# A change to a kernel

A Trainium2 kernel in raw Bass. Each change is traced through the code before it is run; then its result is given, and at the end why.

## The inputs

The reference program's inputs, by name, type and shape:

~~~text
L0_attn_x: float32 [8, 256, 128]
L0_attn_norm_weight: float32 [128]
L0_attn_Wk: float32 [64, 128]
L0_attn_Wv: float32 [128, 128]
L0_attn_Wq: float32 [64, 128]
L0_attn_eta: float32 [64]
L0_attn_Wout: float32 [128, 128]
L0_ffn_Wqkv: float32 [6, 128, 3072]
L0_ffn_q_scale: float32 [6, 64]
L0_ffn_k_scale: float32 [6, 64]
L0_ffn_Wo: float32 [6, 1024, 128]
L0_ffn_ln_g: float32 [6, 128]
L0_ffn_ln_b: float32 [6, 128]
L0_ffn_W1: float32 [6, 128, 682]
L0_ffn_b1: float32 [6, 682]
L0_ffn_W2: float32 [6, 341, 128]
L0_ffn_b2: float32 [6, 128]
~~~

## The kernel

This version passes the check below. Parts that the changes do not touch are left out, as marked.

~~~python
from contextlib import ExitStack
import numpy as np
import concourse.bass as bass
from concourse import mybir
from concourse.alu_op_type import AluOpType as ALU
ACT = mybir.ActivationFunctionType
AX = mybir.AxisListType
F32 = mybir.dt.float32
F32R = mybir.dt.float32r
BF16 = mybir.dt.bfloat16
BATCH, SEQ, DIM = 8, 256, 128
LAYERS, HEADS, HEAD_DIM, WINDOW = 6, 16, 64, 32
INNER = HEADS * HEAD_DIM
PAIRS = HEADS // 2
UNITS = PAIRS // 2
FFN = int(DIM * 4 * 2 / 3)
CHUNKS = [(0, 128), (128, 128), (256, FFN - 256)]
TOKENS = BATCH * SEQ
WINDOWS = SEQ // WINDOW
MASKED = -1e30
NORM_FLOOR = 1e-24
LN_SHIFT = 2.0 ** 20
SMALLS = 13
EPS = 1e-5
def tables():
# ... lines 26 to 47 left out
    mask = np.tile(mask.transpose(1, 0, 2)[:, :, None, :], (1, 1, 4, 1))
# ... lines 49 to 68 left out
MEM = 64
STEPS = 16
STEPS1 = STEPS + 1
MEM_SIZE = MEM * DIM
EPS_RMS, ETA_MIN = 1e-6, 1e-6
MEM_COLS = 2 * MEM + 2 * DIM + 2
GRAM = 2 * STEPS1 + STEPS
# ... lines 76 to 82 left out
CONST_COLS = SEQUENCE0 + BATCH
class Count:
    def __init__(self, layer, stack):
        self.layer, self.stack = layer, stack
    def __call__(self, per, b, k):
        return self.layer * (per * BATCH) + (per * (BATCH * LAYERS * self.stack + b + 2) + k + 1)
    def x(self, b):
        return self.layer * BATCH + (BATCH * (LAYERS + 1) * self.stack + b + 1)
def build(nc, xT, w_qk, w_v, w_o, w_1, w_2, smalls, mem_w, consts, maskc, out, stacks=2, layers=LAYERS):
    x2 = nc.dram_tensor("x2", (DIM, TOKENS), F32, kind="Internal").ap()
    ctx = ExitStack()
    with ctx:
        def sb(name, shape, dt=F32):
            return ctx.enter_context(nc.sbuf_tensor(name, shape, dt))
        def ps(name, cols):
            return ctx.enter_context(nc.psum_tensor(name, [128, cols], F32))
        def sem(name):
            return ctx.enter_context(nc.semaphore(name))
# ... lines 101 to 122 left out
        def sb(name, shape, dt=F32):
            return ctx2.enter_context(nc.sbuf_tensor(name, shape, dt))
# ... lines 125 to 167 left out
        bank_c = ps("bank_c", 512)
        bank_r = ps("bank_r", 512)
# ... lines 170 to 173 left out
        c_full, r_full = sem("c_full"), sem("r_full")
# ... lines 175 to 184 left out
        wvl_done, sum_done = sem("wvl_done"), sem("sum_done")
# ... lines 186 to 191 left out
        xl_done = sem("xl_done")
# ... lines 193 to 195 left out
        wl_done, rots_done = sem("wl_done"), sem("rots_done")
# ... lines 197 to 203 left out
        def chunk_buffers():
            alloc = ExitStack()
            def sb(name, shape):
                return alloc.enter_context(nc.sbuf_tensor(name, shape, F32))
# ... lines 208 to 231 left out
        NCH = SEQ // STEPS
# ... lines 233 to 244 left out
        ROOTS = 2 * STEPS
        GP0 = BATCH * STEPS
        SUMS0 = GP0 + STEPS * STEPS1
        ALL_X = BATCH * (layers + 1)
        class Chunk:
            def __init__(self, it, p):
                self.it, self.p = it, p
            def __call__(self, per, k, ahead=0):
                return self.it * (2 * per) + (per * (self.p + ahead + 2) + k + 1)
# ... lines 254 to 258 left out
            def gram(done):
                sp.wait_ge(gram_done, done(1, 0))
                for b in range(BATCH):
                    sp.dma_start(g.gram_b[b:b + 1, done.p, :, :], g.gram_s[:, GRAM * b:GRAM * b + GRAM]).then_inc(gram_in, 16)
# ... lines 263 to 272 left out
        def mid_pe(pe):
# ... lines 274 to 276 left out
            for c in range(4):
                cols = slice(512 * c, 512 * c + 512)
                pe.wait_ge(mv, 8 * c + 1)
                pe.matmul(bank_c[:, :], mean_w, g.x1[:, cols], start=True, stop=True).then_inc(mp, 1)
                for k_ in (1, 4):
                    pe.wait_ge(ma, 9 * c + k_)
                    pe.matmul(bank_c[:, :], mean_w, g.msq[:, :], start=True, stop=True).then_inc(mp, 1)
                pe.wait_ge(mv, 8 * c + 4)
                pe.matmul(bank_r[0:64, :], wk_T, g.yn[:, cols], start=True, stop=True).then_inc(mp, 1)
                pe.matmul(bank_t[0:64, :], wq_T, g.yn[:, cols], start=True, stop=True).then_inc(mp, 1)
                pe.matmul(bank_m[:, :], wv_T, g.yn[:, cols], start=True, stop=True).then_inc(mp, 1)
# ... lines 288 to 306 left out
            with pe.Fori(0, NCH // 2) as it:
                for p in range(2):
# ... lines 309 to 336 left out
                    pe.matmul(bank_c[0:64, 272:272 + BATCH], g.ones8[:, :], g.diag[:, :], start=True, stop=True)
                    pe.transpose(bank_c[0:STEPS1, 256:256 + BATCH], g.cf[:, :], ident[0:BATCH, 0:BATCH]).then_inc(cf_full, 1)
                    pe.wait_ge(scaled_done2, done(1, 0))
                    pe.wait_ge(rows_done, done(2, 1))
# ... lines 341 to 346 left out
            for c in range(4):
# ... lines 348 to 354 left out
                if c:
                    pe.wait_ge(fin_dve, 2 * c)
                pe.matmul(bank_r[:, :], wout_T, g.mem_T[:, :], start=True, stop=True).then_inc(fin_pe, 1)
        def mid_act(act):
            for s, per in ((rows_done, 2), (gram_done, 1), (gp_done, 1), (root_done, ROOTS)):
                act.sem_inc(s, 2 * per)
            act.preload_act_table_set("natural_log_exp_and_others")
            for c in range(4):
                cols = slice(512 * c, 512 * c + 512)
                for r in range(2):
                    act.wait_ge(mv, 8 * c + 2 + r)
                    act.activation(g.msq[:, :], x[:, cols], ACT.Square).then_inc(ma, 1)
                    act.wait_ge(mp, 6 * c + 2 + r)
                    act.activation(g.mlog[:, :], bank_c[:, :], ACT.Ln, bias=(eps, eps_rms)[r]).then_inc(ma, 1)
                    act.wait_ge(ma, 9 * c + 3 * r + 2)
                    if r:
# ... lines 371 to 400 left out
            with act.Fori(0, NCH // 2) as it:
                for p in range(2):
                    done = Chunk(it, p)
                    act.wait_ge(gp_full, done(1, 0))
                    act.activation(g.gp_s[:, :], bank_r[0:STEPS1, 0:BATCH * STEPS], ACT.Copy).then_inc(gp_done, 1)
                    for i in range(STEPS):
                        act.wait_ge(want_root, done(ROOTS, 2 * i))
# ... lines 408 to 412 left out
            for c in range(4):
                act.wait_ge(fin_pe, 2 * c + 1)
                if c:
                    act.wait_ge(fin_pe, 2 * c)
                act.activation(g.mem_T[:, :], bank_c[:, :], ACT.Copy).then_inc(fin_act, 1)
        def mid_pool(pool):
            for s, per in ((prep_in, 3), (coef_done, 1)):
# ... lines 420 to 422 left out
            PER = 12
# ... lines 424 to 426 left out
                def step(ins):
                    ins.then_inc(coef_step, 1)
                    n[0] += 1
                    pool.wait_ge(coef_step, base + n[0])
# ... lines 431 to 463 left out
        def mid_dve(dve):
            for s, per in ((want_root, ROOTS), (yt_done, 1), (ysq_done, 2), (by_step_done, 1), (cf_done, 2), (scaled_done2, 1), (m_done, 1)):
                dve.sem_inc(s, 2 * per)
            for c in range(4):
# ... lines 468 to 473 left out
                dve.wait_ge(mv, 8 * c + 1)
                dve.tensor_tensor(x[:, cols], g.x1[:, cols], bank_c[:, :], ALU.subtract).then_inc(mv, 1)
                dve.wait_ge(ma, 9 * c + 3)
                dve.wait_ge(mv, 8 * c + 2)
# ... lines 478 to 509 left out
            def chunk(done, base):
                p, n = done.p, [0]
                def step(ins):
                    ins.then_inc(dve_step, 1)
                    n[0] += 1
                    return n[0]
                def need(k):
                    dve.wait_ge(dve_step, base + k)
                def stt(out, in0, scalar, in1, op0, op1):
                    return dve.scalar_tensor_tensor(out=out, in0=in0, scalar=scalar, in1=in1, op0=op0, op1=op1)
                dve.wait_ge(y_full, done(1, 0))
                dve.tensor_copy(g.yt[:, :, :], bank_c[:, 0:2 * STEPS * BATCH].rearrange("p (b j) -> p b j", b=BATCH)).then_inc(yt_done, 1)
                dve.wait_ge(yt_done, done(1, 0))
                dve.tensor_tensor(g.ysq[:, 0, :, :], g.yt[:, :, 0:STEPS], g.yt[:, :, 0:STEPS], ALU.mult).then_inc(ysq_done, 1)
# ... lines 524 to 598 left out
            for c in range(4):
                cols = slice(512 * c, 512 * c + 512)
                dve.wait_ge(fin_pe, 2 * c + 2)
                dve.tensor_tensor(x[:, cols], x[:, cols], bank_r[:, :], ALU.add).then_inc(fin_dve, 1)
                dve.wait_ge(fin_dve, 2 * c + 1)
                dve.tensor_tensor(x[:, cols], x[:, cols], g.x1[:, cols], ALU.add).then_inc(fin_dve, 1)
        block = ctx.enter_context(nc.Block())
        def layer_of(layer, stack):
            return layer + LAYERS * stack
        VALUE_COPIES = (8, 8, 7, 7)
        def roles(b, last):
            nxt = b + 1 if b + 1 < BATCH or not last else None
            return nxt, b >= 0 and (b < BATCH or not last), b - 1 if b >= 1 else None
        @block.sync
        def _(sp):
# ... lines 614 to 619 left out
            for stack in range(stacks):
                if stack:
                    mid_sp(sp)
                def project_weights(layer, n, c):
                    if not isinstance(n, int) or n + c:
                        sp.wait_ge(wl_done, n * UNITS + c)
                    sp.dma_start(raw[:, c % 2, :], w_qk[layer, :, c * INNER:(c + 1) * INNER]).then_inc(raw_in[c % 2], 16)
                    if c == 1:
                        if not isinstance(n, int) or n:
                            sp.wait_ge(wvl_done, n)
                        sp.dma_start(wv_next[:, :], w_v[layer]).then_inc(wv_in, 16)
                        if not isinstance(n, int) or n:
                            sp.wait_ge(rots_done, n * 4)
                        sp.dma_start(qk_scales[:, :], smalls[layer, :, 0:4]).then_inc(scales_in, 16)
                def ffn_weights(layer, done):
                    sp.wait_ge(f_full, done(7, -1, 0))
                    sp.dma_start(wo[:, :, :], w_o[layer].rearrange("(c p) n -> p c n", p=128)).then_inc(wo_in, 16)
                    sp.wait_ge(f_full, done(7, -1, 5))
                    sp.dma_start(w1[:, :], w_1[layer]).then_inc(w1_in, 16)
                    sp.wait_ge(f_full, done(7, -1, 6))
                    sp.dma_start(w2[:, 0:2, :], w_2[layer, 0:256, :].rearrange("(c p) n -> p c n", p=128)).then_inc(w2_in, 16)
                    sp.dma_start(w2[0:FFN - 256, 2, :], w_2[layer, 256:FFN, :]).then_inc(w2_in, 16)
                    sp.wait_ge(x_ready, done.x(7))
                    sp.dma_start(small[:, :], smalls[layer, :, 4:]).then_inc(small_in, 16)
# ... lines 644 to 656 left out
                def slots(layer, streams, last):
                    done = Count(layer, stack)
                    nth = layer_of(layer, stack)
                    for b in streams:
                        nxt, _, _ = roles(b, last)
                        for i in range(4):
                            if b == 1 and i == 0:
                                ffn_weights(layer, done)
                            if not last and (b, i) in NEXT_WEIGHTS:
                                project_weights(layer + 1, nth + 1, NEXT_WEIGHTS[b, i])
                            if nxt is not None:
                                place_values(nxt, i, done)
                NEXT_WEIGHTS = {(2, 0): 0, (2, 1): 1, (6, 1): 2, (6, 2): 3}
# ... lines 670 to 688 left out
        def _(pe):
# ... lines 690 to 693 left out
            pe.wait_ge(setup, 6)
            def project(done, b, u, kind, which, bank, full):
                p = b % 2
                n = 2 * u + kind
                if kind == 0:
                    if which == 0:
                        pe.wait_ge(rq_done, done(4, b, u - 1))
                    else:
                        pe.wait_ge(kn_done, done(4, b, u - 1))
                else:
                    pe.wait_ge(prod_done, done(16, b, 4 * u + which))
                    if which == 0:
                        pe.wait_ge(sq_done, done(8, b, 2 * u))
                for a in range(2):
                    at = u * INNER + ((2 * kind + which) * 2 + a) * 128
                    w = slice(at, at + 128)
                    dst = bank[:, a * SEQ:(a + 1) * SEQ]
                    pe.matmul(dst, wh[:, w], xh[:, p, :], start=True, stop=False)
                    pe.matmul(dst, wl[:, w], xh[:, p, :], start=False, stop=False)
                    last = pe.matmul(dst, wh[:, w], xl[:, p, :], start=False, stop=True)
                last.then_inc(full, 1)
            def values(done, b, m, before):
                p, (j, e) = b % 2, divmod(m, 2)
                before()
                t, w = slice(128 * j, 128 * j + 128), slice(512 * e, 512 * e + 512)
                pe.matmul(bank_m[:, :], xh[:, p, t], wvh[:, w], start=True, stop=False)
                pe.matmul(bank_m[:, :], xh[:, p, t], wvl[:, w], start=False, stop=False)
                pe.matmul(bank_m[:, :], xl[:, p, t], wvh[:, w], start=False, stop=True).then_inc(v_full, 1)
            def norms(done, b, u):
                pe.wait_ge(sq_done, done(8, b, 2 * u + 1))
                pe.wait_ge(o_done, done(4, b - 1, u - 1))
                for a in range(2):
                    for kind in range(2):
                        last = pe.matmul(bank_o[32 * kind:32 * kind + 32, SEQ:2 * SEQ], head_sum[:, a, :], sq[:, kind, a, :],
                                         start=(a == 0), stop=(a == 1))
                last.then_inc(nsum_full, 1)
            def spread_norms(done, b, u):
                pe.wait_ge(rnorml_done, done(4, b, u))
                pe.wait_ge(prod_done, done(16, b, 4 * u + 3))
                for a in range(2):
                    pe.matmul(bank_r[:, a * SEQ:(a + 1) * SEQ], spread[32:64, a, :], rnormh[32:64, :], start=True, stop=False)
                    last = pe.matmul(bank_r[:, a * SEQ:(a + 1) * SEQ], spread[32:64, a, :], rnorml[32:64, :],
                                     start=False, stop=True)
                last.then_inc(spread_full, 1)
                for j in range(2):
                    last = pe.transpose(bank_c[:, SEQ + 32 * j:SEQ + 32 * j + 32], rnorm[0:32, 128 * j:128 * j + 128],
                                        ident[0:32, 0:32])
                last.then_inc(rqt_full, 1)
            def scores(done, b, i):
                p, j, oct_ = b % 2, i // 2, i % 2
                half = 256 * (i % 2)
                pe.wait_ge(kn_done, done(4, b, 2 * oct_ + 1))
                pe.wait_ge(qadd_done, done(4, b, 2 * oct_ + 1))
                pe.wait_ge(diff_done, done(4, b, i - 2))
                for e in range(2):
                    pe.matmul(bank_s[:, 512 * e + half:512 * e + half + 256], identb[:, :], mask[:, j, :],
                              start=True, stop=False, skip_group_check=True)
                for c in range(4):
                    for g in range(4):
                        t = 128 * j + WINDOW * g
                        lo = 0 if t == 0 else WINDOW
                        n = WINDOW + lo
                        for e in range(2):
                            rows = slice(64 * e, 64 * e + 64)
                            s0 = 512 * e + half + 64 * c + WINDOW - lo
                            last = pe.matmul(bank_s[32 * g:32 * g + 32, s0:s0 + n],
                                             q[rows, p, 4 * oct_ + c, t:t + WINDOW], k[rows, p, 4 * oct_ + c, t - lo:t + WINDOW],
                                             start=False, stop=True, skip_group_check=True)
                last.then_inc(s_full, 1)
            def probs_T(done, b, i):
                pe.wait_ge(prob_done, done(4, b, i))
                pe.wait_ge(ot_done, done(4, b, i - 1))
                for c in range(4):
                    last = pe.transpose(bank_t[:, 128 * c:128 * c + 128], prob[:, i % 2, 128 * c:128 * c + 128], ident)
                last.then_inc(pt_full, 1)
# ... lines 769 to 785 left out
            def out_T(done, b, i):
                pe.wait_ge(o_done, done(4, b, i))
                pe.wait_ge(pt_done, done(4, b, i))
                for c in range(4):
                    last = pe.transpose(bank_t[:, 128 * c:128 * c + 128], o[:, i % 2, 128 * c:128 * c + 128], ident)
                last.then_inc(ot_full, 1)
            def ffn(done, b, step, before):
                before()
                if step == 0:
                    pe.wait_ge(ot_done, done(4, b, 3))
                    for c in range(PAIRS):
                        last = pe.matmul(bank_m[:, 0:SEQ], wo[:, c, :], oT[:, c, :], start=(c == 0), stop=(c == PAIRS - 1))
                elif step in (1, 2):
                    if step == 1:
                        pe.wait_ge(fs_done, done(2, b, 1))
                    else:
                        pe.wait_ge(fq_done, done(1, b, 0))
                    last = pe.matmul(bank_m[:, 0:SEQ], mean_w, (fs if step == 1 else fq)[:, :], start=True, stop=True)
                elif step < 6:
                    c0, n = CHUNKS[step - 3]
                    if step == 3:
                        pe.wait_ge(fn_done, done(1, b, 0))
                    pe.matmul(bank_m[0:n, 0:SEQ], w1[:, c0:c0 + n], fn[:, :], start=True, stop=True)
                    last = pe.matmul(bank_m[0:n, SEQ:2 * SEQ], w1[:, FFN + c0:FFN + c0 + n], fn[:, :], start=True, stop=True)
                else:
                    pe.wait_ge(hid_done, done(3, b, 2))
                    for c, (_, n) in enumerate(CHUNKS):
                        last = pe.matmul(bank_m[:, 0:SEQ], w2[0:n, c, :], hid[0:n, c, :], start=(c == 0), stop=(c == 2))
                last.then_inc(f_full, 1)
            for stack in range(stacks):
                if stack:
                    mid_pe(pe)
                for c in range(TOKENS // 512):
                    for h in range(2):
# ... lines 820 to 827 left out
                        else:
                            pe.wait_ge(pro_act, (stack * 4 + c) * 3 + 1)
                            src = sq[:, 0, :, :].rearrange("p a t -> p (a t)")
                        pe.matmul(bank_c[:, :], mean_w, src, start=True, stop=True).then_inc(pro_pe, 1)
                pe.wait_ge(pro_dve, (stack * 4 + 4) * 2)
                pe.wait_ge(setup, 6 + 3 * stack)
                def slots(layer, streams, last):
                    done = Count(layer, stack)
                    nth = layer_of(layer, stack)
                    used = {"m": None}
                    def m_free():
                        if used["m"] is None:
                            pe.wait_ge(x_ready, done.x(7))
                            if streams[0] == 1:
                                pe.wait_ge(v_done, done(4, 1, 3))
                        else:
                            pe.wait_ge(*used["m"])
                    def V(b, w):
                        values(done, b, w, m_free)
                        used["m"] = (v_done, done(4, b, w))
                    def F(b, step):
                        ffn(done, b, step, m_free)
                        used["m"] = [(x1_done, done(1, b, 0)), (fc_done, done(1, b, 0)), (fl_done, done(1, b, 0)),
                                     (hid_done, done(3, b, 0)), (hid_done, done(3, b, 1)), (hid_done, done(3, b, 2)),
                                     (x_ready, done.x(b + BATCH))][step]
                    for b in streams:
                        nxt, att, prev = roles(b, last)
                        for i in range(4):
                            if att:
                                scores(done, b, i)
                            if prev is not None and i > 0:
                                if prev == 0 and i == 2:
                                    pe.wait_ge(w1_in, nth * 16 + 16)
                                F(prev, [None, 1, 3, 5][i])
                            if nxt is not None:
                                if i == 0:
                                    pe.wait_ge(xl_done, done(1, nxt, 0))
                                if nxt % BATCH == 0:
                                    pe.wait_ge(wl_done, (nth + nxt // BATCH) * UNITS + i + 2)
                                project(done, nxt, i, 0, 0, bank_c, c_full)
                                project(done, nxt, i, 0, 1, bank_r, r_full)
                            if att and i:
                                out_T(done, b, i - 1)
                            elif i == 0 and prev is not None:
                                out_T(done, prev, 3)
                            if nxt is not None:
                                if nxt % BATCH == 0 and i == 0:
                                    pe.wait_ge(wvl_done, nth + nxt // BATCH + 1)
                                V(nxt, i)
                                project(done, nxt, i, 1, 0, bank_c, c_full)
                                project(done, nxt, i, 1, 1, bank_r, r_full)
                            if att:
                                probs_T(done, b, i)
                            if nxt is not None:
                                norms(done, nxt, i)
                            if prev is not None:
                                if prev == 0 and i == 0:
                                    pe.wait_ge(wo_in, nth * 16 + 16)
                                if prev == 0 and i == 3:
                                    pe.wait_ge(w2_in, nth * 32 + 32)
                                F(prev, [0, 2, 4, 6][i])
                            if att:
                                attend(done, b, i, nxt is not None)
                            if nxt is not None:
                                spread_norms(done, nxt, i)
                slots(0, range(-1, 1), False)
                if layers > 1:
                    with pe.Fori(0, layers - 1) as layer:
                        slots(layer, range(1, BATCH + 1), False)
                slots(layers - 1, range(1, BATCH + 1), True)
        @block.scalar
        def _(act):
            for s, per in ((sq_done, 8), (log_done, 4), (rnorm_done, 4), (v_done, 4), (prob_done, 4), (pt_done, 4),
                           (ot_done, 4), (xh_done, 1), (fq_done, 1), (fl_done, 1), (fr_done, 1), (gelu_done, 3)):
                act.sem_inc(s, 2 * per)
            act.wait_ge(const_in, 32)
            act.preload_act_table_set("natural_log_exp_and_others")
            for stack in range(stacks):
                if stack:
                    mid_act(act)
                for c in range(TOKENS // 512):
# ... lines 909 to 912 left out
                    act.wait_ge(pro_pe, at * 2 + 2)
                    act.activation(diff[:, 0, :], bank_c[:, :], ACT.Ln, bias=eps).then_inc(pro_act, 1)
                    act.wait_ge(pro_act, at * 3 + 2)
                    act.activation(diff[:, 1, :], diff[:, 0, :], ACT.Exp, scale=-0.5).then_inc(pro_act, 1)
                def slots(layer, streams, last):
                    done = Count(layer, stack)
                    nth = layer_of(layer, stack)
                    def to_xh(b):
                        act.wait_ge(xs_done, done(2, b, 1))
                        act.wait_ge(r_full, done(8, b - 2, 7))
                        act.wait_ge(v_full, done(4, b - 2, 3))
                        act.activation(xh[:, b % 2, :], xs[:, b % 2, :], ACT.Copy).then_inc(xh_done, 1)
                    def square(b, u, kind):
                        act.wait_ge(c_full, done(8, b, 2 * u + kind))
                        if kind == 0:
                            act.wait_ge(nsum_full, done(4, b, u - 1))
                        act.activation(sq[:, kind, :, :], bank_c[:, :].rearrange("p (a t) -> p a t", a=2), ACT.Square)\
                            .then_inc(sq_done, 1)
                    def values_out(b, m):
                        act.wait_ge(v_full, done(4, b, m))
                        used, of = (m - 2, b) if m >= 2 else (m + 2, b - 1)
                        act.wait_ge(v_in[used], done(16 * VALUE_COPIES[used], of, 16 * VALUE_COPIES[used] - 1))
                        act.activation(v_rows_s[:, m % 2, :], bank_m[:, :], ACT.Copy).then_inc(v_done, 1)
                    def rnorms(b, u):
                        act.wait_ge(clamp_done, done(4, b, u))
                        act.activation(nlog[:, :], nsum[:, :], ACT.Ln).then_inc(log_done, 1)
                        act.wait_ge(log_done, done(4, b, u))
                        act.wait_ge(rqt_full, done(4, b, u - 1))
                        act.activation(rnormh[:, :], nlog[:, :], ACT.Exp, bias=norm_bias, scale=-0.5)
                        act.activation(rnorm[:, :], nlog[:, :], ACT.Exp, bias=norm_bias, scale=-0.5).then_inc(rnorm_done, 1)
                    def exps(b, i):
                        act.wait_ge(scaled_done, done(4, b, i))
                        act.wait_ge(pt_full, done(4, b, i - 2))
                        act.wait_ge(sum_done, done(4, b, i - 2))
                        act.activation(prob[:, i % 2, :], diff[:, i % 2, :], ACT.Exp).then_inc(prob_done, 1)
                    def probs_out(b, i):
                        act.wait_ge(pt_full, done(4, b, i))
                        act.wait_ge(o_full, done(4, b, i - 2))
                        act.activation(probT[:, i % 2, :], bank_t[:, :], ACT.Copy).then_inc(pt_done, 1)
                    def out_out(b, i):
                        act.wait_ge(ot_full, done(4, b, i))
                        act.wait_ge(f_full, done(7, b - 1, 0))
                        j, oct_ = i // 2, i % 2
                        act.activation(oT[:, 4 * oct_:4 * oct_ + 4, 128 * j:128 * j + 128],
                                       bank_t[:, :].rearrange("p (c t) -> p c t", c=4), ACT.Copy).then_inc(ot_done, 1)
                    def gelu(b, c):
                        n = CHUNKS[c][1]
                        act.wait_ge(f_full, done(7, b, 3 + c))
                        act.wait_ge(hid_done, done(3, b, c - 1))
                        act.activation(gl[0:n, :], bank_m[0:n, SEQ:2 * SEQ], ACT.Gelu, bias=small[0:n, 6 + c:7 + c])\
                            .then_inc(gelu_done, 1)
                    def fvar(b):
                        act.wait_ge(f_full, done(7, b, 2))
                        act.wait_ge(fm_done, done(1, b - 1, 0))
                        act.activation(fl[:, :], bank_m[:, 0:SEQ], ACT.Ln, bias=eps).then_inc(fl_done, 1)
                        act.wait_ge(fl_done, done(1, b, 0))
                        act.activation(fr[:, :], fl[:, :], ACT.Exp, scale=-0.5).then_inc(fr_done, 1)
                    def split(n, u, stream, i):
                        act.wait_ge(raw_in[u % 2], n * 32 + 16 * (u // 2 + 1))
                        act.wait_ge(r_full, done(8, stream, 2 * i + 1))
                        act.activation(wh[:, u * INNER:(u + 1) * INNER], raw[:, u % 2, :], ACT.Copy).then_inc(wh_done, 1)
                    def next_wv(n, stream):
                        act.wait_ge(wv_in, n * 16 + 16)
                        act.wait_ge(v_full, done(4, stream, 3))
                        act.activation(wvh[:, :], wv_next[:, :], ACT.Copy).then_inc(wvh_done, 1)
                    if streams[0] < 0:
                        to_xh(0)
                        for u in range(UNITS):
                            split(nth, u, -1, 3)
                            if u == 0:
                                next_wv(nth, -1)
                    for b in streams:
                        nxt, att, prev = roles(b, last)
                        for i in range(4):
                            if prev is not None and i == 2:
                                gelu(prev, 0)
                                act.preload_act_table_set("natural_log_exp_and_others")
                            if nxt is not None:
                                square(nxt, i, 0)
                            if prev is not None and i == 1:
                                act.wait_ge(fc_done, done(1, prev, 0))
                                act.wait_ge(f_full, done(7, prev - 1, 2))
                                act.activation(fq[:, :], fc[:, :], ACT.Square).then_inc(fq_done, 1)
                            if att and i:
                                out_out(b, i - 1)
                            elif i == 0 and prev is not None:
                                out_out(prev, 3)
                            if att:
                                exps(b, i)
                            if nxt is not None:
                                square(nxt, i, 1)
                                values_out(nxt, i)
                            if att:
                                probs_out(b, i)
                            if nxt is not None:
                                rnorms(nxt, i)
                            if prev is not None:
                                if i == 1:
                                    fvar(prev)
                                if i == 2:
                                    gelu(prev, 1)
                                    gelu(prev, 2)
                                    act.preload_act_table_set("natural_log_exp_and_others")
                            if i == 1 and (b + 2 < BATCH or not last):
                                to_xh(b + 2)
                            if nxt == BATCH - 1 and not last:
                                split(nth + 1, i, nxt, i)
                                if i == 3:
                                    next_wv(nth + 1, nxt)
                slots(0, range(-1, 1), False)
                if layers > 1:
                    with act.Fori(0, layers - 1) as layer:
                        slots(layer, range(1, BATCH + 1), False)
                slots(layers - 1, range(1, BATCH + 1), True)
        @block.vector
        def _(dve):
            for s, per in ((prod_done, 16), (clamp_done, 4), (rnorml_done, 4), (rq_done, 4), (kn_done, 4), (max_done, 4), (diff_done, 4),
                           (sum_done, 4), (rsum_done, 4), (o_done, 4), (xl_done, 1), (x1_done, 1), (fs_done, 2), (fc_done, 1),
                           (fm_done, 1), (fn_done, 1), (hid_done, 3), (xs_done, 2)):
                dve.sem_inc(s, 2 * per)
            dve.sem_inc(wl_done, 1)
            dve.wait_ge(const_in, 32)
            dve.tensor_copy(identb[:, :], ident).then_inc(setup, 1)
            dve.tensor_copy(mask[:, :, :], xo[:, :].rearrange("p (f n) -> p f n", f=2)).then_inc(setup, 1)
            dve.tensor_copy(spread_r[:, :], const[0:64, SPREAD0:BIAS0]).then_inc(setup, 1)
            dve.wait_ge(setup, 3)
            for stack in range(stacks):
                if stack:
                    mid_dve(dve)
                    dve.wait_ge(coef_done, NCH + 3)
# ... lines 1043 to 1050 left out
                for c in range(TOKENS // 512):
# ... lines 1052 to 1054 left out
                    if c == 0:
                        dve.wait_ge(*((x2_out, 16) if stack else (x_in, 16)))
                    dve.tensor_tensor(xc, xc, bank_c[:, :], ALU.subtract).then_inc(pro_dve, 1)
                    dve.wait_ge(pro_act, at * 3 + 3)
                    dve.wait_ge(pro_dve, at * 2 + 1)
# ... lines 1060 to 1062 left out
                def slots(layer, streams, last):
                    done = Count(layer, stack)
                    nth = layer_of(layer, stack)
                    def shift_tokens(b):
                        dve.wait_ge(x_ready, done.x(b))
                        dve.wait_ge(xl_done, done(1, b - 2, 0))
                        p, at = b % 2, SEQ * (b % BATCH)
                        dve.tensor_copy(xs[0:64, p, :], x[0:64, at:at + SEQ]).then_inc(xs_done, 1)
                        dve.tensor_copy(xs[64:128, p, 1:], x[64:128, at:at + SEQ - 1]).then_inc(xs_done, 1)
                    def to_xl(b):
                        dve.wait_ge(xh_done, done(1, b, 0))
                        dve.tensor_tensor(xl[:, b % 2, :], xs[:, b % 2, :], xh[:, b % 2, :].bitcast(F32), ALU.subtract)\
                            .then_inc(xl_done, 1)
                    def product(b, u, kind, which):
                        bank, full = ((bank_c, c_full), (bank_r, r_full))[which]
                        dve.wait_ge(full, done(8, b, 2 * u + kind))
                        if which == 0:
                            dve.wait_ge(sq_done, done(8, b, 2 * u + kind))
                            dve.wait_ge((qadd_done, kadd_done)[kind], done(4, b, u - 1))
                        table = rots[:, 2 * kind + which, :].unsqueeze(1).to_broadcast([128, 2, SEQ])
                        dve.tensor_tensor(prod[:, 2 * kind + which, :, :], bank[:, :].rearrange("p (a t) -> p a t", a=2),
                                          table, ALU.mult).then_inc(prod_done, 1)
                    def clamp(b, u):
                        dve.wait_ge(nsum_full, done(4, b, u))
                        dve.wait_ge(rnorm_done, done(4, b, u - 1))
                        dve.tensor_scalar(nsum[:, :], bank_o[0:64, SEQ:2 * SEQ], NORM_FLOOR, LN_SHIFT, ALU.max, ALU.mult)\
                            .then_inc(clamp_done, 1)
                    def low_norms(b, u):
                        dve.wait_ge(rnorm_done, done(4, b, u))
                        dve.tensor_tensor(rnorml[:, :], rnorm[:, :], rnormh[:, :].bitcast(F32), ALU.subtract).then_inc(rnorml_done, 1)
                    def norms_out(b, u):
                        dve.wait_ge(rqt_full, done(4, b, u))
                        if u == 0:
                            dve.wait_ge(scaled_done, done(4, b - 2, 3))
                        dve.tensor_copy(rq[:, b % 2, :, 4 * u:4 * u + 4],
                                        bank_c[:, SEQ:SEQ + 64].rearrange("p (j h) -> p j h", j=2)[:, :, 0:4])\
                            .then_inc(rq_done, 1)
                        dve.wait_ge(spread_full, done(4, b, u))
                        dve.wait_ge(kadd_done, done(4, b, u))
                        ku = k[:, b % 2, 2 * u:2 * u + 2, :]
                        dve.tensor_tensor(ku, ku, bank_r[:, :].rearrange("p (a t) -> p a t", a=2), ALU.mult)\
                            .then_inc(kn_done, 1)
                    def shift_scores(b, i):
                        half = 256 * (i % 2)
                        s4 = bank_s[:, :].rearrange("p (e n) -> p e n", e=2)[:, :, half:half + 256]\
                            .rearrange("p e (c k) -> p e c k", c=4)
                        m = smax[:, i % 2, :].rearrange("p (e c) -> p e c", e=2)
                        dve.wait_ge(s_full, done(4, b, i))
                        dve.tensor_reduce(m, s4, AX.X, ALU.max).then_inc(max_done, 1)
                        dve.wait_ge(max_done, done(4, b, i))
                        dve.wait_ge(prob_done, done(4, b, i - 2))
                        d = diff[:, i % 2, :].rearrange("p (c e k) -> p e c k", c=4, e=2)
                        for e in range(2):
                            last = dve.tensor_tensor(d[:, e, :, :], s4[:, e, :, :],
                                                     m[:, e, :].unsqueeze(2).to_broadcast([128, 4, 64]), ALU.subtract)
                        last.then_inc(diff_done, 1)
# ... lines 1119 to 1135 left out
                    def ffn(b, step):
                        xb = x[:, SEQ * b:SEQ * b + SEQ]
                        dve.wait_ge(f_full, done(7, b, step))
                        if step == 0:
                            dve.tensor_tensor(xb, xb, bank_m[:, 0:SEQ], ALU.add).then_inc(x1_done, 1)
                            dve.wait_ge(x1_done, done(1, b, 0))
                            dve.tensor_copy(fs[0:64, :], xb[0:64, :]).then_inc(fs_done, 1)
                            dve.tensor_copy(fs[64:128, 1:], xb[64:128, 0:SEQ - 1]).then_inc(fs_done, 1)
                        elif step == 1:
                            dve.wait_ge(fs_done, done(2, b, 1))
                            dve.tensor_tensor(fc[:, :], fs[:, :], bank_m[:, 0:SEQ], ALU.subtract).then_inc(fc_done, 1)
                        elif step == 2:
                            dve.wait_ge(fr_done, done(1, b, 0))
                            dve.tensor_tensor(fc[:, :], fc[:, :], fr[:, :], ALU.mult).then_inc(fm_done, 1)
                            dve.wait_ge(fm_done, done(1, b, 0))
                            if b == 0:
                                dve.wait_ge(small_in, nth * 16 + 16)
                            dve.tensor_scalar(fn[:, :], fc[:, :], small[:, 0:1], small[:, 1:2], ALU.mult, ALU.add)\
                                .then_inc(fn_done, 1)
                        elif step < 6:
                            c, n = step - 3, CHUNKS[step - 3][1]
                            dve.wait_ge(gelu_done, done(3, b, c))
                            dve.scalar_tensor_tensor(out=hid[0:n, c, :], in0=bank_m[0:n, 0:SEQ], scalar=small[0:n, 3 + c:4 + c],
                                                     in1=gl[0:n, :], op0=ALU.add, op1=ALU.mult).then_inc(hid_done, 1)
                        else:
                            dve.scalar_tensor_tensor(out=xb, in0=bank_m[:, 0:SEQ], scalar=small[:, 2:3], in1=xb,
                                                     op0=ALU.add, op1=ALU.add).then_inc(x_ready, 1)
                    def split(n, u):
                        dve.wait_ge(wh_done, n * UNITS + u + 1)
                        sec = slice(u * INNER, (u + 1) * INNER)
                        dve.tensor_tensor(wl[:, sec], raw[:, u % 2, :], wh[:, sec].bitcast(F32), ALU.subtract)\
                            .then_inc(wl_done, 1)
                    def split_wv(n):
                        dve.wait_ge(wvh_done, n + 1)
                        dve.tensor_tensor(wvl[:, :], wv_next[:, :], wvh[:, :].bitcast(F32), ALU.subtract).then_inc(wvl_done, 1)
                    def rotary(n):
                        dve.wait_ge(scales_in, n * 16 + 16)
                        for t in range(4):
                            dve.tensor_scalar(rots[:, t, :], rot[:, t, :], qk_scales[:, t:t + 1], None, ALU.mult)\
                                .then_inc(rots_done, 1)
                        dve.wait_ge(rots_done, n * 4 + 4)
                    if streams[0] < 0:
                        shift_tokens(0)
                        to_xl(0)
                        split(nth, 0)
                        split_wv(nth)
                        rotary(nth)
                        for u in range(1, UNITS):
                            split(nth, u)
                    for b in streams:
                        nxt, att, prev = roles(b, last)
                        for i in range(4):
                            if i == 0 and (b + 2 < BATCH or not last):
                                shift_tokens(b + 2)
                            if att:
                                shift_scores(b, i)
                            if prev is not None and i > 0:
                                ffn(prev, [None, 1, 3, 5][i])
                            if nxt is not None:
                                for kind in range(2):
                                    for which in range(2):
                                        product(nxt, i, kind, which)
                                clamp(nxt, i)
                            if nxt is not None:
                                low_norms(nxt, i)
                            if prev is not None:
                                ffn(prev, [0, 2, 4, 6][i])
                            if att:
                                out_norm(b, i)
                            if nxt is not None:
                                norms_out(nxt, i)
                            if i == 1 and (b + 2 < BATCH or not last):
                                to_xl(b + 2)
                            if nxt == BATCH - 1 and not last:
                                split(nth + 1, i)
                                if i == 3:
                                    split_wv(nth + 1)
                                    rotary(nth + 1)
                slots(0, range(-1, 1), False)
                if layers > 1:
                    with dve.Fori(0, layers - 1) as layer:
                        slots(layer, range(1, BATCH + 1), False)
                slots(layers - 1, range(1, BATCH + 1), True)
            dve.wait_ge(x_ready, BATCH * (LAYERS + 1) * (stacks - 1) + BATCH * (layers + 1))
            for c in range(4):
                cols = slice(512 * c, 512 * c + 512)
                dve.wait_ge(xo_in, 16 * c + 16)
                dve.scalar_tensor_tensor(out=x[:, cols], in0=x[:, cols], scalar=0.5, in1=xo[:, :], op0=ALU.mult, op1=ALU.add)\
                    .then_inc(end_dve, 1)
        @block.gpsimd
        def _(pool):
# ... lines 1227 to 1229 left out
            for stack in range(stacks):
                if stack:
                    mid_pool(pool)
                def slots(layer, streams, last):
                    done = Count(layer, stack)
                    def scale_scores(b, i):
                        pool.wait_ge(diff_done, done(4, b, i))
                        if i < 2:
                            pool.wait_ge(rq_done, done(4, b, 3))
                        d = diff[:, i % 2, :].rearrange("p (h k) -> p h k", k=64)
                        r = rq[:, b % 2, i // 2, 8 * (i % 2):8 * (i % 2) + 8].unsqueeze(2).to_broadcast([128, 8, 64])
                        pool.tensor_tensor(d, d, r, ALU.mult).then_inc(scaled_done, 1)
                    def rotate(b, u, kind):
                        pool.wait_ge(prod_done, done(16, b, 4 * u + 2 * kind + 1))
                        pool.wait_ge(s_full, done(4, b - 2, 3))
                        dst = (q, k)[kind][:, b % 2, 2 * u:2 * u + 2, :]
                        pool.tensor_tensor(dst, prod[:, 2 * kind, :, :], prod[:, 2 * kind + 1, :, :], ALU.add)\
                            .then_inc((qadd_done, kadd_done)[kind], 1)
                    for b in streams:
                        nxt, att, _ = roles(b, last)
                        for i in range(4):
                            if att:
                                scale_scores(b, i)
                            if nxt is not None:
                                rotate(nxt, i, 0)
                                rotate(nxt, i, 1)
# ... lines 1256 to 1261 left out
def layout(inputs):
# ... lines 1263 to 1265 left out
    def swapped(w, axis):
        parts = np.split(w, w.shape[axis] // half, axis)
        return np.concatenate([parts[i ^ 1] for i in range(len(parts))], axis)
    wq, wk, wv = np.split(wqkv, 3, -1)
    wv = wv.reshape(LAYERS, DIM, PAIRS, 2, HEAD_DIM).transpose(0, 1, 3, 2, 4).reshape(LAYERS, DIM, INNER)
    w_qk = np.stack([w.reshape(LAYERS, DIM, UNITS, -1) for w in (wq, swapped(wq, 2), wk, swapped(wk, 2))], 3)
    w_qk = w_qk.reshape(LAYERS, DIM, 4 * INNER)
    qs, ks = a["L0_ffn_q_scale"], a["L0_ffn_k_scale"]
# ... lines 1274 to 1290 left out
def kernel(**inputs):
# ... lines 1292 to 1295 left out
    for name, a in layout(inputs).items():
        a = np.ascontiguousarray(a)
        arrays[f"in_{name}"] = a
        args.append(nc.dram_tensor(f"in_{name}", a.shape, mybir.dt.from_np(a.dtype), kind="ExternalInput").ap())
    args.append(nc.dram_tensor("out", (DIM, TOKENS), F32, kind="ExternalOutput").ap())
# ... lines 1301 to 1304 left out
~~~

## The check

Each version is built for the chip and then run in the instruction-level simulator with its race detector on. The run must end, and the outputs must be finite and agree with the reference within bounds. A version can fail by a data race, a semaphore race, a deadlock, NaN or inf, wrong values, a read of memory that it has not written, or a refusal by the build. The simulator fills memory that was never written with NaN and refuses most reads of bytes that still belong to an earlier tile. The race detector takes semaphore waits and drains, with what follows from them, as order. Queue order serves between TensorE's matmuls and transposes, except in the row-tile case below; on another engine it does not order a compute instruction's write after an earlier compute instruction's read, whatever the distance. It also counts as data races, when nothing orders them, two engines on one PSUM bank and 32-partition quadrant, reads included; two matmuls from different row tiles of one tiling mode into one bank and quadrant; and two Pool instructions in which different Q7 cores both read or both write the same 16 partitions, the cores being counted from each operand's start partition. A wait on an engine's compute instruction covers its earlier compute instructions. Most reads of SBUF or PSUM bytes last written under another tensor's name are refused, padding included.

## Change 1, to the kernel above

~~~diff
--- before.py
+++ after.py
@@ -855,25 +855,25 @@
                         for i in range(4):
                             if att:
                                 scores(done, b, i)
+                            if nxt is not None:
+                                if i == 0:
+                                    pe.wait_ge(xl_done, done(1, nxt, 0))
+                                if nxt % BATCH == 0 and i == 0:
+                                    pe.wait_ge(wvl_done, nth + nxt // BATCH + 1)
+                                if nxt % BATCH == 0:
+                                    pe.wait_ge(wl_done, (nth + nxt // BATCH) * UNITS + i + 2)
+                                V(nxt, i)
+                                project(done, nxt, i, 0, 0, bank_c, c_full)
+                                project(done, nxt, i, 0, 1, bank_r, r_full)
                             if prev is not None and i > 0:
                                 if prev == 0 and i == 2:
                                     pe.wait_ge(w1_in, nth * 16 + 16)
                                 F(prev, [None, 1, 3, 5][i])
-                            if nxt is not None:
-                                if i == 0:
-                                    pe.wait_ge(xl_done, done(1, nxt, 0))
-                                if nxt % BATCH == 0:
-                                    pe.wait_ge(wl_done, (nth + nxt // BATCH) * UNITS + i + 2)
-                                project(done, nxt, i, 0, 0, bank_c, c_full)
-                                project(done, nxt, i, 0, 1, bank_r, r_full)
                             if att and i:
                                 out_T(done, b, i - 1)
                             elif i == 0 and prev is not None:
                                 out_T(done, prev, 3)
                             if nxt is not None:
-                                if nxt % BATCH == 0 and i == 0:
-                                    pe.wait_ge(wvl_done, nth + nxt // BATCH + 1)
-                                V(nxt, i)
                                 project(done, nxt, i, 1, 0, bank_c, c_full)
                                 project(done, nxt, i, 1, 1, bank_r, r_full)
                             if att:
@@ -984,11 +984,12 @@
                     for b in streams:
                         nxt, att, prev = roles(b, last)
                         for i in range(4):
+                            if nxt is not None:
+                                values_out(nxt, i)
+                                square(nxt, i, 0)
                             if prev is not None and i == 2:
                                 gelu(prev, 0)
                                 act.preload_act_table_set("natural_log_exp_and_others")
-                            if nxt is not None:
-                                square(nxt, i, 0)
                             if prev is not None and i == 1:
                                 act.wait_ge(fc_done, done(1, prev, 0))
                                 act.wait_ge(f_full, done(7, prev - 1, 2))
@@ -1001,7 +1002,6 @@
                                 exps(b, i)
                             if nxt is not None:
                                 square(nxt, i, 1)
-                                values_out(nxt, i)
                             if att:
                                 probs_out(b, i)
                             if nxt is not None:
@@ -1009,6 +1009,7 @@
                             if prev is not None:
                                 if i == 1:
                                     fvar(prev)
+                                    act.preload_act_table_set("gelu_and_others")
                                 if i == 2:
                                     gelu(prev, 1)
                                     gelu(prev, 2)
@@ -1189,12 +1190,14 @@
                                 shift_tokens(b + 2)
                             if att:
                                 shift_scores(b, i)
+                            if nxt is not None:
+                                for which in range(2):
+                                    product(nxt, i, 0, which)
                             if prev is not None and i > 0:
                                 ffn(prev, [None, 1, 3, 5][i])
                             if nxt is not None:
-                                for kind in range(2):
-                                    for which in range(2):
-                                        product(nxt, i, kind, which)
+                                for which in range(2):
+                                    product(nxt, i, 1, which)
                                 clamp(nxt, i)
                             if nxt is not None:
                                 low_norms(nxt, i)
~~~

### Trace

1. Hunks.
- PE: `V(nxt, i)` and `project(..., 0, 0/1, ...)` move ahead of `F(prev, [None,1,3,5][i])`, and the `wvl_done` wait moves with `V`. This touches bank_m, bank_c, bank_r, v_full, c_full, r_full and the `used["m"]` chain.
- ACT: `values_out(nxt, i)` and `square(nxt, i, 0)` move to the slot head, before `gelu(prev, 0)`. This touches v_rows_s, sq, v_done, sq_done.
- ACT: `values_out` leaves its place after `square(nxt, i, 1)`.
- ACT: `preload_act_table_set("gelu_and_others")` is added after `fvar(prev)`.
- DVE: the kind 0 products move before the odd `ffn` step; the kind 1 products stay after it.

2. Operands of the moved `V`. `V(0,0)` reads xh, xl, wvh and wvl. `pe.wait_ge(xl_done, done(1, nxt, 0))` covers xl; `to_xl` waits for xh_done first, so xh is covered too. `wvl_done` >= 1 covers wvl, and `split_wv` waits for wvh_done before it. In the prologue neither DVE nor ACT needs a PE result of this slot for these, so `V(0,0)` is released. For nxt = 8, `split_wv(nth + 1)` runs at b = 6, i = 3, one stream earlier. This closes.

3. First use of bank_m per segment. With `used["m"]` None, PE waits `x_ready` at `done.x(7)`, and for streams[0] == 1 also `v_done` at `done(4, 1, 3)`. Segment -1..0 ends its bank_m use with V(1,3), since prev is None there. The looped segment ends with F(7,6), whose reader raises x_ready. Both last readers are still named.

4. bank_m order at b = 1 (prev = 0, nxt = 2), slots 0 to 2.
- Slot 0: V(2,0), F(0,0). F0 waits for v_done of (2,0), raised by ACT at its slot head.
- Slot 1: V(2,1) waits x1_done (DVE, slot 0). F(0,1) waits v_done. F(0,2) waits fc_done. ACT's Square of fc waits fc_done after `square(2,1,0)`, whose c_full comes before F1 on PE. DVE's products of kind 0 precede `ffn(0,1)` and need only that c_full, r_full and sq_done. No cycle.
- Slot 2: V(2,2) waits fl_done from `fvar` at the end of ACT slot 1. F(0,3) waits v_done (2,2), at the ACT slot 2 head, before `gelu(0, 0)`. F(0,4) waits hid_done for chunk 0, which needs gelu 0. That is released.

5. Does ACT ask in slot 2 for anything PE issues only in slot 3? The end of ACT slot 2 reads `gelu(prev, 1)`, `gelu(prev, 2)`. `gelu` waits `f_full` at `done(7, b, 3 + c)`. For c = 1 that is F(0,4), issued at the end of PE slot 2. For c = 2 it is F(0,5), and `F(prev, [None, 1, 3, 5][i])` issues step 5 in slot 3. So ACT stands in slot 2 until PE has passed F(0,5) in slot 3.

6. What precedes F(0,5) on PE now? After scores(1,3) comes V(2,3). Its m_free is hid_done for chunk 1, which needs only gelu(0,1), so V(2,3) runs and sets `used["m"] = (v_done, done(4, 2, 3))`. The projections need rq_done and kn_done of (2,2), from `norms_out(2,2)`; its rnorm comes from `rnorms(2,2)`, before gelu(0,1) on ACT, so they are released. Then `ffn(done, 0, 5, m_free)` calls `before()`, which waits v_done.

7. Numbers, layer 0, stack 0. `done(4, 2, 3)` = 4*(2+2)+4 = 20. v_done starts at 8 by `act.sem_inc(s, 2 * per)`; streams 0 and 1 bring it to 16, and values_out(2,0), (2,1), (2,2) to 19. The twentieth increment is `values_out(2, 3)`, now at the head of ACT slot 3, behind gelu(0,2). gelu(0,2) waits f_full at 7*2+6 = 20, the increment belonging to F(0,5). The initial f_full increment is in left-out lines, but `done(7, 0, 5)` names F(0,5).

8. Can another queue break it? v_done is incremented per slot only by `values_out`, and this F increment only by PE. ACT executes its waits in stream order. PE waits for ACT slot 3, ACT waits for PE F5. In the old order F(0,5) came before V(2,3) and waited only hid_done chunk 1, so ACT could leave gelu(0,2). The cycle is closed on every schedule.

9. Remaining places. The gelu preload stands after fvar's Exp; up to gelu(0,0) ACT issues Copy and Square, and the natural-log set is loaded again after gelu 0. Cheap functions such as copy are in every set; the Trainium skill does not name Square there, yet the tables would affect speed or values only, later than the hang matters. The early `square(nxt, i, 0)` keeps its nsum_full wait, so sq is not overwritten before `norms` reads it. `values_out` keeps its v_in wait for v_rows_s.

10. Weighing. No race was found in the moved accesses, and bank_m reuse remains guarded. The certain fault is the cycle at b = 1, slot 3: PE at v_done >= 20 before F(0,5), ACT at f_full >= 20 in gelu(0,2) before values_out(2,3). The forecast is that the run stops with PE and ACT waiting on each other in the first layer.

Verdict before the run: it deadlocks (chance of passing: 2 in 100).

### Result

The version deadlocked.

~~~text
DeadlockException: Deadlock detected!
simulate(): machine quiescent with 13 timeline(s) still parked — deadlock:
  Core 0: ACT waits for PE, PE waits for ACT.
  The program has branches, so an instruction said to be still to come may never run.
  Core 0: ACT is stuck at I-21741 (RegisterAlu, just before kernel.py:962): f_full (Sem106) is 19 and must be >= 20. PE I-2551 (Matmult, kernel.py:797) adds 1 on each pass of its loop, and PE is stuck in that loop at I-2984; 223 more instructions would add to it.
  Core 0: PE is stuck at I-2984 (Matmult, kernel.py:808): v_done (Sem114) is 19 and must be >= 20. ACT I-21581 (Activation, kernel.py:935) adds 1 on each pass of its loop, and ACT is stuck in that loop at I-21741; 119 more instructions would add to it.
  Core 0: DVE is stuck at I-27156 (EventSemaphore, just before kernel.py:1084): sq_done (Sem111) is 38 and must be >= 39. ACT I-21590 (Activation, kernel.py:929) adds 1 on each pass of its loop, and ACT is stuck in that loop at I-21741; 239 more instructions would add to it.
  Core 0: PL is stuck at I-35198 (EventSemaphore, just before kernel.py:1249): prod_done (Sem134) is 76 and must be >= 78. DVE I-26968 (TensorTensor, kernel.py:1084) adds 1 on each pass of its loop, and DVE is stuck in that loop at I-27156; 479 more instructions would add to it.
  Core 0: SP is stuck at I-231 (DMACopy, kernel.py:655): v_done (Sem114) is 19 and must be >= 20. ACT I-21581 (Activation, kernel.py:935) adds 
~~~

## Trying a fix

Steps 5 to 8 found this cycle: ACT lacks `f_full` 20 (has 19) in `gelu(0, 2)`, PE lacks `v_done` 20 (has 19) before `F(0, 5)`. The repair must put `values_out(2, 3)` ahead of `gelu(0, 2)`; moving that gelu to slot 3 keeps the early V.

~~~diff
--- before.py
+++ after.py
@@ -991,4 +991,7 @@
                                 gelu(prev, 0)
                                 act.preload_act_table_set("natural_log_exp_and_others")
+                            if prev is not None and i == 3:
+                                gelu(prev, 2)
+                                act.preload_act_table_set("natural_log_exp_and_others")
                             if prev is not None and i == 1:
                                 act.wait_ge(fc_done, done(1, prev, 0))
@@ -1013,6 +1016,4 @@
                                 if i == 2:
                                     gelu(prev, 1)
-                                    gelu(prev, 2)
-                                    act.preload_act_table_set("natural_log_exp_and_others")
                             if i == 1 and (b + 2 < BATCH or not last):
                                 to_xh(b + 2)
~~~

V(2,3) needs only hid_done of chunk 1, so ACT raises v_done to 20 at its slot 3 head; F(0,5) then runs and releases gelu(0,2), before DVE's `ffn(0, 5)` needs it. Gelu order and counts stay. Only Copy and Square run between gelu 1 and gelu 2, and Exp follows the restored table. The main risk is a hidden wait in the left-out `place_values`, or a race that the hang covered; neither looks likely. Chance of passing: 85 in 100.

The patched version passed the check.

The pass confirms that the cycle is gone and that no further fault fails the check; the patched version was not run on a chip. The patch cures the fault and keeps the early V. It moves `gelu(prev, 2)` and the table load after it to slot 3, behind `values_out(nxt, 3)` and `square(nxt, 3, 0)`; ACT's `out_out(b, 2)` and `exps(b, 3)` stand behind that gelu as they did before the patch. The cause's "must put `values_out(2, 3)` ahead of `gelu(0, 2)`" is too strong: the kernel before the change has gelu(0,2) first and passes, with the old order on PE, ACT and DVE. Issuing F(0,5) before V(2,3) on PE alone would break this cycle but close another. V(2,3) would then wait for `hid_done` of chunk 2, which DVE raises in `ffn(0, 5)`, behind `product(2, 3, 0, 0)`. That product waits for `square(2, 3, 0)`, which stands on ACT behind `values_out(2, 3)`, and this waits for V(2,3).

## Why change 1 failed

The rule that decides the case is in the code and the message: an engine's stream cannot pass its own unmet wait. The Trainium skill's page on hangs names an unsatisfiable set of semaphore waits as a cause, so a chip would hang as well (not run). Before the change, F(0,5) came before V(2,3) and its bank_m wait was only `hid_done` of chunk 1, which DVE raises once gelu(0,1) is done.

The trace in hindsight. One detail of step 4 is false: DVE's kind 0 products do not need only `c_full`, `r_full` and `sq_done`, because `product` with `which == 0` also waits for `qadd_done` at `done(4, b, u - 1)`. For slot 1 that is Pool's rotation of slot 0, so the step's finding of no cycle stands. Steps 5 to 8 decided it. The result settles step 7's reliance on left-out lines for the initial `f_full` count. It also confirms that PE gets through slots 0 to 2 of stream 1, as step 4 traced. The added gelu preload, which step 9 left open for Square, is kept by the patched version, so it caused no failure in the check; that settles nothing about the chip's tables.

To carry over. When the order in which two producers share one buffer, such as a PSUM bank, is swapped, check each reader's engine for the same order: here, whether ACT drains the new occupant before it waits for the matmul queued behind that drain, including waits at the end of the previous slot.
